# A change to a kernel

A Trainium2 kernel in raw Bass. Each change is traced through the code before it is run; then its result is given, and at the end why.

## The inputs

From the reference program:

~~~python
kernel_name = 'mk_conv_attn_hybrid_d2_conv_nhwc256_r4_ff904c'
~~~

The reference program's inputs, by name, type and shape:

~~~text
x: float32 [2, 16, 16, 64]
L0_conv_in_proj_w: float32 [64, 256]
L0_conv_conv_w: float32 [128, 128, 3, 3]
L0_conv_conv_b: float32 [128]
L0_conv_xproj_w: float32 [192, 128]
L0_conv_dt_w: float32 [4, 128, 16]
L0_conv_dt_b: float32 [4, 128]
L0_conv_A_logs: float32 [4, 128, 16]
L0_conv_Ds: float32 [4, 128]
L0_conv_out_proj_w: float32 [128, 64]
L1_attn_Wq: float32 [64, 64]
L1_attn_bq: float32 [64]
L1_attn_Wk: float32 [64, 64]
L1_attn_bk: float32 [64]
L1_attn_Wv: float32 [64, 64]
L1_attn_bv: float32 [64]
L1_ffn_router_w: float32 [8, 64]
L1_ffn_w1: float32 [8, 682, 64]
L1_ffn_w2: float32 [8, 64, 682]
L1_ffn_w3: float32 [8, 682, 64]
~~~

## The kernel

This version passes the check below. Parts that the changes do not touch are left out, as marked.

~~~python
import concourse.bass as bass
from concourse import mybir
from contextlib import ExitStack
FP32 = mybir.dt.float32
BF16 = mybir.dt.bfloat16
FP32R = mybir.dt.float32r
ALU = mybir.AluOpType
ACT = mybir.ActivationFunctionType
AX = mybir.AxisListType
B, H, W, C = 2, 16, 16, 64
L = H * W
T = B * L
P = 128
NT = T // P
D = 2 * C
N = 16
R = 16
K = 4
G = 32
E = 8
HID = 682
BODY = 4
LAG = 4
PAIRS = E // 2
STEPS = -(-2 * HID // P)
SHARED = HID // P
CUT = HID - SHARED * P
GROUPS = SHARED + 1
# ... lines 29 to 36 stand in the diff
def hybrid_kernel(nc, x_grp, x_chan, x_tok, in_proj, conv_w, conv_b, xproj, dt_wb, a_logs, d_skip,
                  out_proj, w_qkv, w_router, w_up, w_down, out):
    ctx = ExitStack()
    with ctx:
        def sb(name, shape, dt=FP32):
            return ctx.enter_context(nc.sbuf_tensor(name, shape, dt))
        def sem(name):
            return ctx.enter_context(nc.semaphore(name))
        ps = ctx.enter_context(nc.psum_tensor("ps", [P, 8, 512], FP32))
        xg = sb("xg", [B * G, 2 * L])
        xc = sb("xc", [C, T])
        xt = sb("xt", [P, NT, C])
        w_in = sb("w_in", [C, 2 * D])
        w_conv = sb("w_conv", [D, TAPS, D])
# ... lines 51 to 57 stand in the diff
        dsk = sb("dsk", [D, K])
        w_out = sb("w_out", [D, C])
        wqkv = sb("wqkv", [C + 1, 3, C])
        w_rt = sb("w_rt", [C, E])
        wraw = sb("wraw", [2 * C, 2, 2, 2, HID])
        wup = sb("wup", [2 * C, 2, 2, 2, HID], FP32R)
        wdn = sb("wdn", [P, 2, STEPS + 1, C])
        ident = sb("ident", [P, P])
        flip = sb("flip", [D, D])
        sel_row = sb("sel_row", [3 * 2 * N, 2 * N], BF16)
# ... lines 68 to 70 left out
        st_g = sb("st_g", [B * G, 6])
        mr_g = sb("mr_g", [B * G, 2])
        sd_g = sb("sd_g", [B * G, 1])
        mr_c = sb("mr_c", [C, B, 2])
        xn = sb("xn", [C, T])
        xpad = sb("xpad", [D, B, H + 2, W + 2])
# ... lines 77 to 92 stand in the diff
        st = sb("st", [P, NT, 6])
        mv = sb("mv", [P, NT, 2])
        sd = sb("sd", [P, NT])
# ... lines 96 to 123 left out
        key = sb("key", [P, NT, E])
        oh1 = sb("oh1", [P, NT, E])
        oh2 = sb("oh2", [P, NT, E])
# ... lines 127 to 140 stand in the diff
        down_in = [sem(f"down_in{i}") for i in range(2)]
        slot_ready = [sem(f"slot_ready{i}") for i in range(2)]
        w_rounded, fT_kept = (sem(n) for n in ("w_rounded", "fT_kept"))
        stored = sem("stored")
        pool_step = sem("pool_step")
        dve_step = sem("dve_step")
        warm_set = sem("warm_set")
# ... lines 148 to 168 stand in the diff
        y_ready, yg_ready, op_ready = (sem(n) for n in ("y_ready", "yg_ready", "op_ready"))
        var_ready, sdt_ready, tn_ready, tnT_ready, tnT_kept = (
            sem(n) for n in ("var_ready", "sdt_ready", "tn_ready", "tnT_ready", "tnT_kept"))
        qk_ready, v_ready, q_kept, k_kept, v_kept, s_ready, mx_ready, pr_ready = (
            sem(n) for n in ("qk_ready", "v_ready", "q_kept", "k_kept", "v_kept", "s_ready",
                             "mx_ready", "pr_ready"))
        prT_ready, prT_kept_a, prT_kept_d, o_ready = (
            sem(n) for n in ("prT_ready", "prT_kept_a", "prT_kept_d", "o_ready"))
        fT_ready, lo_ready, lsub_ready, le_ready = (
            sem(n) for n in ("fT_ready", "lo_ready", "lsub_ready", "le_ready"))
        acc_set, f_split = sem("acc_set"), sem("f_split")
        up_ready, silu_ready, glu_ready, down_done, y_kept, yT_ready, y_added, res_ready = (
            sem(n) for n in ("up_ready", "silu_ready", "glu_ready", "down_done", "y_kept", "yT_ready",
                             "y_added", "res_ready"))
        def tile_rows(s):
            return min(P, 2 * HID - ORDER[s] * P)
# ... lines 185 to 193 stand in the diff
        def wait(eng, s, value):
# ... lines 195 to 232 stand in the diff
            sp.dma_start(w_rt[:], w_router).then_inc(qkv_in, 16)
            def load_raw(pair):
                for half in range(2):
                    sp.dma_start(wraw[half * C:(half + 1) * C, pair % 2],
                                 w_up[:, pair]).then_inc(raw_in[pair % 2], 16)
            def load_down(pair):
# ... lines 239 to 242 left out
                for dst, src in (
# ... lines 244 to 249 left out
                    sp.dma_start(dst, src).then_inc(down_in[pair % 2], 16)
            sp.wait_ge(shared_zero, 1)
# ... lines 252 to 254 left out
            for pair in range(2, PAIRS):
                sp.wait_ge(slot_ready[pair % 2], splits_through(pair - 2))
                load_raw(pair)
            for pair in range(2, PAIRS):
                sp.wait_ge(down_done, GROUPS * (pair - 1))
                load_down(pair)
            sp.wait_ge(res_ready, 1)
            sp.dma_start(out, res[:]).then_inc(stored, 16)
            sp.wait_ge(stored, 16)
        @block.gpsimd
        def _(pool):
            done = [0]
            def step(ins):
                done[0] += 1
                ins.then_inc(pool_step, 1)
            def wait_steps():
                pool.wait_ge(pool_step, done[0])
# ... lines 272 to 283 left out
            for part in range(3):
                wait_steps()
                step(nc.gpsimd.affine_select(out=sel_row[:], in_=sel_row[:], compare_op=ALU.not_equal, fill=1.0,
                                             base=-2 * N * part, pattern=[[-1, 2 * N]], channel_multiplier=1))
            wait_steps()
            step(nc.gpsimd.affine_select(out=minus[:], in_=minus[:], compare_op=ALU.not_equal, fill=-1.0,
                                         base=0, pattern=[[0, 2], [-1, 6 * N]], channel_multiplier=1))
# ... lines 291 to 297 stand in the diff
                    for copy in range(3):
                        at = col + 2 * N * copy
                        step(nc.gpsimd.tensor_copy(w_rep[:, k, at:at + N], w_xp[:, half, row:row + N]))
            step(nc.gpsimd.memset(band[:], 0.0))
            step(nc.gpsimd.iota(rank[:], pattern=[[-1, E]], base=E, channel_multiplier=0,
                                allow_small_or_imprecise_dtypes=True))
            for sign in (1, -1):
                wait_steps()
                step(nc.gpsimd.affine_select(out=band[:], in_=band[:], compare_op=ALU.is_ge, fill=NEG, base=REACH,
# ... lines 307 to 339 stand in the diff
                    wait(pool, scanned, n + 1)
                    if q % 2 == 0:
# ... lines 342 to 370 stand in the diff
                last = nc.scalar.activation(xpad[:, b, 1:H + 1, 1:W + 1],
                                            ps[:, 0, b * L:(b + 1) * L].rearrange("p (h w) -> p h w", h=H), ACT.Copy)
# ... lines 373 to 442 stand in the diff
            nc.scalar.preload_act_table_set("exp_and_others")
            act.wait_ge(tnT_ready, 2)
            nc.scalar.activation(tnT[0:C, L:T], ps[0:C, 3, 0:L], ACT.Copy).then_inc(tnT_kept, 1)
            act.wait_ge(qk_ready, 1)
            nc.scalar.activation(qT[:], ps[0:C, 0, :], ACT.Copy).then_inc(q_kept, 1)
            act.wait_ge(v_ready, 1)
            nc.scalar.activation(v[:], ps[:, 4, 0:NT * C].rearrange("p (t c) -> p t c", t=NT), ACT.Copy).then_inc(v_kept, 1)
# ... lines 450 to 455 left out
            nc.scalar.activation(prT[:, 2:4], ps[:, 1, :], ACT.Copy).then_inc(prT_kept_a, 1)
            nc.scalar.preload_act_table_set("sqrt_and_others")
            act.wait_ge(var_ready, 2 * NT)
            nc.scalar.activation(sd[:], mv[:, :, 1], ACT.Sqrt, bias=eps[:]).then_inc(sdt_ready, 1)
            nc.scalar.preload_act_table_set("exp_and_others")
            act.wait_ge(fT_ready, 1)
            nc.scalar.activation(fT[:], ps[0:C, 2, :], ACT.Copy).then_inc(fT_kept, 1)
            act.wait_ge(lsub_ready, 1)
            nc.scalar.activation(le[:], lo[:], ACT.Exp).then_inc(le_ready, 1)
            nc.scalar.preload_act_table_set("silu_and_others")
            def keep_pair(pair):
# ... lines 467 to 472 stand in the diff
                    rows = tile_rows(s)
                    act.wait_ge(up_ready, S + 1)
                    wait(act, glu_ready, S - 1)
                    nc.scalar.activation(si[0:rows, S % 2, :], ps[0:rows, BANK_H + 2 * (S % 3), :],
# ... lines 477 to 482 stand in the diff
            done = [0]
            def chain(ins):
# ... lines 485 to 492 stand in the diff
            chain(nc.vector.bn_aggr(mr_g[:], st_g[:]))
            chain(nc.vector.tensor_scalar(mr_g[:, 1:2], mr_g[:, 1:2], 1e-5, None, ALU.add))
            dve.wait_ge(sd_ready, 1)
            nc.vector.reciprocal(mr_g[:, 1:2], sd_g[:]).then_inc(mr_ready, 1)
            dve.wait_ge(mrc_ready, 1)
            nc.vector.tensor_copy(mr_c[:], ps[0:C, 7, 0:2 * B].rearrange("p (b s) -> p b s", b=B)).then_inc(mrc_copied, 1)
            dve.wait_ge(mrc_copied, 1)
            dve.wait_ge(xc_in, 16)
            for b in range(B):
                last = nc.vector.tensor_scalar(xn[:, b * L:(b + 1) * L], xc[:, b * L:(b + 1) * L], mr_c[:, b, 0:1],
# ... lines 503 to 540 stand in the diff
                    dve.wait_ge(b_ready, n + 1)
                    nc.vector.tensor_tensor(driven(q), driven(q), du[:, k % 2, :], ALU.mult).then_inc(b_used, 1)
                def scan(q):
                    n = k * N + BODY * i + q
                    dve.wait_ge(da_ready, n + 1)
                    dve.wait_ge(b_used, n + 1)
                    wait(dve, weighted, n - BODY + 1)
                    nc.vector.tensor_tensor_scan(hs[:, q, :], da[:, q].rearrange("p b l -> p (b l)"),
                                                 driven(q), 0.0, ALU.mult, ALU.add).then_inc(scanned, 1)
                times_b(0)
                for q in range(1, BODY):
# ... lines 552 to 568 stand in the diff
                one = slice(b * L, (b + 1) * L)
                nc.vector.tensor_tensor(yg[:, one], ps[:, BANK_Y, one], zs[:, one], ALU.mult).then_inc(yg_ready, 1)
            dve.wait_ge(op_ready, 1)
            dve.wait_ge(xt_in, 16)
            def over(ap, n):
                return ap.unsqueeze(2).broadcast_to([P, NT, n])
            def layer_norm(src, turn):
                for t in range(NT):
                    last = step(nc.vector.bn_stats(st[:, t, :], src[:, t, :]))
                dve.wait_ge(dve_step, last)
# ... lines 579 to 598 left out
            nc.vector.tensor_copy(tnT[0:C, 0:L], ps[0:C, 1, 0:L]).then_inc(tnT_kept, 1)
            dve.wait_ge(qk_ready, 2)
            for b in range(B):
                nc.vector.tensor_copy(kT[:, b * L:(b + 1) * L], ps[0:C, 2, b * L:(b + 1) * L]).then_inc(k_kept, 1)
            for b in range(B):
# ... lines 604 to 608 left out
                nc.vector.tensor_scalar(nm[:, two], mx[:, two], -(C ** -0.5), None, ALU.mult).then_inc(mx_ready, 1)
# ... lines 610 to 623 left out
            nc.vector.tensor_tensor(fl[:], ps[:, 2, :], fh[:].bitcast(FP32), ALU.subtract).then_inc(f_split, 1)
# ... lines 625 to 627 left out
            nc.vector.tensor_tensor(lo[:], lps, over(g1[:], E), ALU.subtract).then_inc(lsub_ready, 1)
# ... lines 629 to 645 left out
            def gate_step(s):
# ... lines 647 to 660 left out
                elif s == 6:
                    chain(nc.vector.tensor_tensor(pb[:], pb[:], over(g3[:], E), ALU.mult))
                    chain(nc.vector.tensor_tensor(gate[:], oh1[:], pb[:], ALU.mult))
            def add_pair(pair):
                dve.wait_ge(yT_ready, pair + 1)
                g_ap = gate[:, :, 2 * pair:2 * pair + 2].unsqueeze(3).broadcast_to([P, NT, 2, C])
                nc.vector.tensor_tensor(gy[:], ps[:, BANK_O + pair % 2, :].rearrange("p (t e c) -> p t e c", t=NT, e=2),
                                        g_ap, ALU.mult).then_inc(y_added, 1)
                dve.wait_ge(y_added, 2 * pair + 1)
# ... lines 670 to 689 stand in the diff
            nc.vector.tensor_tensor(res[:], t1[:], t2[:], ALU.add).then_inc(res_ready, 1)
        @block.tensor
        def _(pe):
            def keep_warm(count, bank=BANK_WARM):
                for _ in range(count):
                    nc.tensor.matmul(ps[:, bank, :], warm[:, 0:P], warm[:], start=True, stop=True)
            pe.wait_ge(warm_set, 1)
            keep_warm(WARM_UP)
            pe.wait_ge(mr_ready, 1)
            pe.wait_ge(pool_step, 6)
            for b in range(B):
# ... lines 701 to 712 stand in the diff
                last = nc.tensor.matmul(ps[:, 2, :], w_conv[:, tap, :],
# ... lines 714 to 794 stand in the diff
            pe.wait_ge(out_in, 16)
            for t in range(NT):
                pe.wait_ge(yg_ready, t // 2 + 1)
                last = nc.tensor.matmul(ps[:, 0, t * C:(t + 1) * C], yg[:, t * P:(t + 1) * P], w_out[:], start=True, stop=True)
            last.then_inc(op_ready, 1)
            keep_warm(12)
# ... lines 801 to 840 left out
            for t in range(NT):
                pe.wait_ge(tn_ready, B + t // 2 + 1)
# ... lines 843 to 850 left out
            def ups(pair, s):
                S = STEPS * pair + s
                rows, at = tile_rows(s), ORDER[s] * P
                wait(pe, glu_ready, S - 2)
# ... lines 855 to 862 left out
                last.then_inc(up_ready, 1)
            def downs(pair, j):
                pe.wait_ge(glu_ready, STEPS * pair + min(2 * j + 2, STEPS))
                if j == 0:
                    pe.wait_ge(down_in[pair % 2], 16 * 5 * (pair // 2 + 1))
                    wait(pe, y_added, 2 * (pair - 2) + 1)
                    pe.wait_ge(lsub_ready, 1)
                for e in range(2):
                    s = min(2 * j + e, STEPS - 1)
# ... lines 872 to 878 stand in the diff
                for t in range(NT):
                    last = nc.tensor.transpose(ps[:, BANK_O + pair % 2, t * P:(t + 1) * P], ysb[:, t * P:(t + 1) * P],
                                               ident[:])
                last.then_inc(yT_ready, 1)
            for pair in range(PAIRS):
# ... lines 884 to 895 stand in the diff
def kernel(**inputs):
    import numpy as _np
# ... lines 898 to 931 left out
~~~

## The check

Each version is built for the chip and then run in the instruction-level simulator with its race detector on. The run must end, and the outputs must be finite and agree with the reference within bounds. A version can fail by a data race, a semaphore race, a deadlock, NaN or inf, wrong values, a read of memory that it has not written, or a refusal by the build. The simulator fills memory that was never written with NaN and refuses most reads of bytes that still belong to an earlier tile.

## Change 1, to the kernel above

~~~diff
--- before.py
+++ after.py
@@ -29,8 +29,9 @@
 ORDER = [t for j in range(SHARED) for t in (j, SHARED + 1 + j)] + [SHARED]
 TAPS = 9
 WARM_UP = 10
-PIECE_AT = [48, 51, 54, 57]
-ROUND_AT = [(1, 0), (1, 3), (2, 0), (2, 3)]
+GATED = 4 * BODY
+PIECE_AT = [15, 18, 24, 27, 33, 39, 43, 47]
+ROUND_AT = [10, 13, 28, 31]
 REACH = 3
 WIN = P + 4
 NEG = -1.0e30
@@ -51,7 +52,10 @@
         b_conv = sb("b_conv", [D, 1])
         w_xp = sb("w_xp", [D, K // 2, 2 * R + 4 * N])
         w_rep = sb("w_rep", [D, K, 3 * 2 * N])
-        w_dt = sb("w_dt", [2 * R + 1, K, D])
+        w_dt = sb("w_dt", [2 * R, K, D])
+        w_xpT = sb("w_xpT", [2 * R, K // 2, D])
+        w_comb = sb("w_comb", [D, K, D])
+        b_dt = sb("b_dt", [D, K])
         a_log = sb("a_log", [D, K * N])
         a_exp = sb("a_exp", [D, K * N])
         a_neg = sb("a_neg", [D, K * N])
@@ -77,16 +81,16 @@
         zs = sb("zs", [D, T])
         u = sb("u", [D, K, T])
         d_cross = sb("d_cross", [D, K // 2, D])
-        dtr = sb("dtr", [2 * R + 1, K // 2, T])
         bc = sb("bc", [3 * 2 * N, 2, T], BF16)
         minus = sb("minus", [3 * 2 * N, 2 * 3 * 2 * N], BF16)
-        ex = sb("ex", [D, K, T])
-        rd = sb("rd", [D, 3, T])
-        delta = sb("delta", [D, 2, T])
+        left = sb("left", [3 * 2 * N, T])
+        mid = sb("mid", [3 * 2 * N, T], BF16)
+        delta = sb("delta", [D, K, T])
         du = sb("du", [D, 2, T])
         rings = sb("rings", [D, 4, BODY * T])
         da = rings[:, 0].rearrange("p (q b l) -> p q b l", q=BODY, b=B)
         hs, cs, hc = (rings[:, r].rearrange("p (q t) -> p q t", q=BODY) for r in (1, 2, 3))
+        gated = rings[:].rearrange("p r (q t) -> p (r q) t", q=BODY)
         yg = sb("yg", [D, T])
         t1 = sb("t1", [P, NT, C])
         t2 = sb("t2", [P, NT, C])
@@ -127,14 +131,11 @@
         pb2 = sb("pb2", [P, NT, E])
         gate = sb("gate", [P, NT, E])
         si = sb("si", [P, 2, T])
-        gl = sb("gl", [P, 4, T])
         ysb = sb("ysb", [P, T])
-        lg = [si[:, 0], si[:, 1], ysb[:], gl[:, 3]]
         gy = sb("gy", [P, NT, 2, C])
-        above = {1: gy[:].rearrange("p t e c -> p (t e c)"), 2: gl[:, 1], 3: gl[:, 2]}
         acc = sb("acc", [P, NT, 2, C])
         res = sb("res", [P, NT, C])
-        warm = gl[:, 0, 0:T // 2].bitcast(BF16)
+        warm = sb("warm", [P, T], BF16)
         x_in, xc_in, xt_in, win_in, conv_in, prm_in, qkv_in, out_in = (
             sem(n) for n in ("x_in", "xc_in", "xt_in", "win_in", "conv_in", "prm_in", "qkv_in", "out_in"))
         raw_in = [sem(f"raw_in{i}") for i in range(2)]
@@ -148,21 +149,20 @@
         dt_zero = sem("dt_zero")
         shared_zero = sem("shared_zero")
         pad_zero = sem("pad_zero")
-        dtr_set = sem("dtr_set")
-        rounding_ready = sem("rounding_ready")
-        above_kept = sem("above_kept")
+        xp_in, dt_in = sem("xp_in"), sem("dt_in")
+        xpT_ready, xpT_kept, comb_ready, comb_kept = (
+            sem(n) for n in ("xpT_ready", "xpT_kept", "comb_ready", "comb_kept"))
+        left_ready, mid_ready = sem("left_ready"), sem("mid_ready")
         da_zero = sem("da_zero")
-        all_but_ln = sem("all_but_ln")
         sd_ready, mr_ready, mrc_ready, mrc_copied, xn_ready = (
             sem(n) for n in ("sd_ready", "mr_ready", "mrc_ready", "mrc_copied", "xn_ready"))
         flip_ready = sem("flip_ready")
         xi_ready, xi_padded, conv_ready, u_ready, z_done = (
             sem(n) for n in ("xi_ready", "xi_padded", "conv_ready", "u_ready", "z_done"))
-        dtr_ready, dtr_kept, proj_ready, rest_ready, part_kept = (
-            sem(n) for n in ("dtr_ready", "dtr_kept", "proj_ready", "rest_ready", "part_kept"))
+        proj_ready, rest_ready, part_kept = (
+            sem(n) for n in ("proj_ready", "rest_ready", "part_kept"))
         aexp_ready, aneg_ready, diag_ready = (sem(n) for n in ("aexp_ready", "aneg_ready", "diag_ready"))
-        dt_ready, abs_ready, ex_ready, log_ready, delta_ready, du_ready = (
-            sem(n) for n in ("dt_ready", "abs_ready", "ex_ready", "log_ready", "delta_ready", "du_ready"))
+        dt_ready, delta_ready, du_ready = (sem(n) for n in ("dt_ready", "delta_ready", "du_ready"))
         b_ready, b_used, c_ready, c_kept, da_ready, scanned, weighted, summed = (
             sem(n) for n in ("b_ready", "b_used", "c_ready", "c_kept", "da_ready", "scanned",
                              "weighted", "summed"))
@@ -185,9 +185,9 @@
         def groups_through(S):
             return GROUPS * (S // STEPS) + S % STEPS // 2 + 1
         def splits_through(pair):
-            return (len(PIECE_AT) if pair % 2 == 0 else 1) + pair // 2
+            return 4 * (pair // 2 + 1)
         def rounds_through(pair):
-            return 2 * min(pair + 1, 2) + max(pair - 1, 0)
+            return 2 * min(pair + 1, 2) + 4 * max(pair - 1, 0)
         block = ctx.enter_context(nc.Block())
         def driven(q):
             return ps[:, BANKS_IN[q], :]
@@ -195,38 +195,32 @@
             if isinstance(value, int) and value <= 0:
                 return
             eng.wait_ge(s, value)
-        def states_loop(eng, body, written_out=()):
+        def states_loop(body):
             for k in range(K):
-                body(k, 0)
-                if k in written_out:
-                    for i in range(1, N // BODY - 1):
-                        body(k, i)
-                else:
-                    with eng.Fori(1, N // BODY - 1) as i:
-                        body(k, i)
-                body(k, N // BODY - 1)
+                for i in range(N // BODY):
+                    body(k, i)
         BANK_B, BANK_XP, BANK_C, BANK_Y = 0, 2, 4, 6
-        BANKS_DT = (7, 3, 4, 6)
-        BANKS_DTR = (5, 1)
+        BANKS_DT = (7, 3, 4, 5)
         BANKS_IN = (0, 1, 3, 7)
+        BANK_XPT, BANK_COMB = 3, 4
         BANK_WARM = 4
-        PRM_IN = 16 * 7
+        PRM_IN = 16 * 4
         BANK_H, BANK_O = 0, 6
         @block.sync
         def _(sp):
             sp.dma_start(xg[:], x_grp).then_inc(x_in, 16)
             sp.dma_start(xc[:], x_chan).then_inc(xc_in, 16)
             sp.dma_start(w_in[:], in_proj).then_inc(win_in, 16)
+            sp.dma_start(w_xp[:], xproj).then_inc(xp_in, 16)
+            sp.wait_ge(dt_zero, 1)
+            for odd in range(2):
+                sp.dma_start(w_dt[odd * R:(odd + 1) * R].rearrange("r (h o) d -> r h o d", o=2)[:, :, odd],
+                             dt_wb[0:R].rearrange("r (h o) d -> r h o d", o=2)[:, :, odd]).then_inc(dt_in, 16)
             sp.dma_start(w_conv[:], conv_w).then_inc(conv_in, 16)
-            sp.dma_start(w_xp[:], xproj).then_inc(prm_in, 16)
             sp.dma_start(b_conv[:], conv_b).then_inc(prm_in, 16)
             sp.dma_start(a_log[:], a_logs).then_inc(prm_in, 16)
             sp.dma_start(dsk[:], d_skip).then_inc(prm_in, 16)
-            sp.wait_ge(dt_zero, 1)
-            for odd in range(2):
-                sp.dma_start(w_dt[odd * R:(odd + 1) * R].rearrange("r (h o) d -> r h o d", o=2)[:, :, odd],
-                             dt_wb[0:R].rearrange("r (h o) d -> r h o d", o=2)[:, :, odd]).then_inc(prm_in, 16)
-            sp.dma_start(w_dt[2 * R:2 * R + 1], dt_wb[R:R + 1]).then_inc(prm_in, 16)
+            sp.dma_start(b_dt[:], dt_wb[R].rearrange("k d -> d k"), allow_slow_non_contiguous=True).then_inc(prm_in, 16)
             sp.dma_start(xt[:], x_tok).then_inc(xt_in, 16)
             sp.dma_start(w_out[:], out_proj).then_inc(out_in, 16)
             sp.dma_start(wqkv[:], w_qkv).then_inc(qkv_in, 16)
@@ -291,7 +285,7 @@
             wait_steps()
             step(nc.gpsimd.affine_select(out=minus[:], in_=minus[:], compare_op=ALU.is_ge, fill=0.0,
                                          base=-2 * N, pattern=[[-2 * N, 2], [0, 6 * N]], channel_multiplier=1))
-            pool.wait_ge(prm_in, PRM_IN)
+            pool.wait_ge(xp_in, 16)
             for k in range(K):
                 half, odd = k // 2, k % 2
                 for col, row in [(0, 2 * R + N * odd), (N, 2 * R + 2 * N + N * odd)]:
@@ -307,33 +301,16 @@
                                              pattern=[[sign * (L - WIN - P), 2], [sign, WIN]], channel_multiplier=-sign))
             step(nc.gpsimd.memset(pr[:], 0.0))
             step(nc.gpsimd.memset(eps[:], 1e-5))
-            for k in range(1, K):
-                pool.wait_ge(ex_ready, k + 1)
-                if k == 3:
-                    pool.wait_ge(delta_ready, 1)
-                nc.gpsimd.tensor_scalar(rd[:, k % 3, :], ex[:, k, :], 1.0, -1.0, ALU.add, ALU.add).then_inc(rounding_ready, 1)
-                pool.wait_ge(rounding_ready, 2 * k - 1)
-                nc.gpsimd.tensor_tensor(rd[:, k % 3, :], ex[:, k, :], rd[:, k % 3, :], ALU.subtract).then_inc(rounding_ready, 1)
-            def prepare(k, part):
-                rounding = rd[:, k % 3, :]
-                if part == 0:
-                    pool.wait_ge(rounding_ready, 2 * k)
-                    pool.wait_ge(above_kept, len(above))
-                    nc.gpsimd.tensor_tensor(rounding, above[k], rounding, ALU.add).then_inc(all_but_ln, 1)
-                elif part == 1:
-                    pool.wait_ge(all_but_ln, k)
-                    pool.wait_ge(log_ready, k + 1)
-                    nc.gpsimd.tensor_tensor(delta[:, k % 2, :], rounding, lg[k], ALU.add).then_inc(delta_ready, 1)
-                elif part == 2:
-                    pool.wait_ge(delta_ready, k + 1)
-                    pool.wait_ge(u_ready, K)
-                    nc.gpsimd.tensor_tensor(du[:, k % 2, :], delta[:, k % 2, :], u[:, k, :], ALU.mult).then_inc(du_ready, 1)
-            def low_piece(piece, n):
+            def times_u(k):
+                pool.wait_ge(delta_ready, k + 1)
+                pool.wait_ge(u_ready, (1, 3, 2, 4)[k])
+                nc.gpsimd.tensor_tensor(du[:, k % 2, :], delta[:, k, :], u[:, k, :], ALU.mult).then_inc(du_ready, 1)
+            def low_piece(pair, piece, n):
                 pool.wait_ge(weighted, n + 1)
-                pool.wait_ge(w_rounded, rounds_through(0))
-                low = (slice(C, 2 * C), 0, piece // 2, piece % 2)
-                nc.gpsimd.tensor_tensor(wup[low], wraw[low], wup[low].bitcast(FP32), ALU.subtract).then_inc(slot_ready[0], 1)
-                pool.wait_ge(slot_ready[0], piece + 1)
+                pool.wait_ge(w_rounded, rounds_through(pair))
+                low = (slice(C, 2 * C), pair, piece // 2, piece % 2)
+                nc.gpsimd.tensor_tensor(wup[low], wraw[low], wup[low].bitcast(FP32), ALU.subtract).then_inc(slot_ready[pair], 1)
+                pool.wait_ge(slot_ready[pair], piece + 1)
             def body(k, i):
                 for q in range(BODY):
                     n = k * N + BODY * i + q
@@ -342,29 +319,20 @@
                         wait(pool, c_kept, k * N // 2 + BODY // 2 * i + q // 2 + 1)
                     wait(pool, summed, n - BODY + 1)
                     nc.gpsimd.tensor_tensor(hc[:, q], hs[:, q], cs[:, q], ALU.mult).then_inc(weighted, 1)
-                    if k + 1 < K and isinstance(i, int) and i == 0:
-                        prepare(k + 1, q)
-                    if isinstance(n, int) and n in PIECE_AT:
-                        low_piece(PIECE_AT.index(n), n)
-            states_loop(nc.gpsimd, body, written_out=(K - 1,))
-            pool.wait_ge(weighted, K * N)
-            pool.wait_ge(up_ready, 1)
-            for pair in range(1, PAIRS):
-                if pair >= 2:
-                    pool.wait_ge(raw_in[pair % 2], 32 * (pair // 2 + 1))
-                    pool.wait_ge(up_ready, STEPS * (pair - 1))
-                    nc.gpsimd.tensor_copy(wup[:, pair % 2], wraw[:, pair % 2]).then_inc(w_rounded, 1)
-                pool.wait_ge(w_rounded, rounds_through(pair))
-                nc.gpsimd.tensor_tensor(wup[C:2 * C, pair % 2], wraw[C:2 * C, pair % 2],
-                                        wup[C:2 * C, pair % 2].bitcast(FP32), ALU.subtract
-                                        ).then_inc(slot_ready[pair % 2], 1)
-                pool.wait_ge(slot_ready[pair % 2], splits_through(pair))
+                    if n in (5, N + 5, 2 * N + 4):
+                        times_u(k + 1)
+                    elif n in PIECE_AT:
+                        low_piece(PIECE_AT.index(n) // 4, PIECE_AT.index(n) % 4, n)
+            times_u(0)
+            states_loop(body)
         @block.scalar
         def _(act):
             nc.scalar.preload_act_table_set("sqrt_and_others")
             act.wait_ge(dve_step, 3)
             nc.scalar.activation(sd_g[:], mr_g[:, 1:2], ACT.Sqrt).then_inc(sd_ready, 1)
             nc.scalar.preload_act_table_set("silu_and_others")
+            act.wait_ge(xpT_ready, K // 2)
+            nc.scalar.activation(w_xpT[:].rearrange("r h c -> r (h c)"), ps[0:2 * R, BANK_XPT, 0:K // 2 * D], ACT.Copy).then_inc(xpT_kept, 1)
             act.wait_ge(xi_ready, 1)
             act.wait_ge(pad_zero, 1)
             for b in range(B):
@@ -373,70 +341,64 @@
                 last.then_inc(xi_padded, 1)
             act.wait_ge(xi_ready, 2)
             nc.scalar.activation(zs[:], ps[:, 1, :], ACT.Silu).then_inc(z_done, 1)
+            nc.scalar.preload_act_table_set("exp_and_others")
             act.wait_ge(prm_in, PRM_IN)
+            nc.scalar.activation(a_exp[:], a_log[:], ACT.Exp).then_inc(aexp_ready, 1)
+            nc.scalar.preload_act_table_set("silu_and_others")
             act.wait_ge(conv_ready, 1)
             nc.scalar.activation(u[:, 0, :], ps[:, 2, :], ACT.Silu, bias=b_conv[:]).then_inc(u_ready, 1)
             def by_columns(ap, inner):
                 return ap.rearrange(f"p (b {inner}) -> p b w h", b=B, h=H, w=W)
             nc.scalar.activation(by_columns(u[:, 2, :], "w h"), by_columns(ps[:, 2, :], "h w"), ACT.Silu,
                                  bias=b_conv[:]).then_inc(u_ready, 1)
-            nc.scalar.preload_act_table_set("exp_and_others")
-            nc.scalar.activation(a_exp[:], a_log[:], ACT.Exp).then_inc(aexp_ready, 1)
-            def keep_dtr(half):
-                act.wait_ge(dtr_ready, half + 1)
-                nc.scalar.activation(dtr[0:2 * R, half, :], ps[0:2 * R, BANKS_DTR[half], :], ACT.Copy).then_inc(dtr_kept, 1)
             def keep_part(k, part):
-                if isinstance(part, int) and part == 0:
+                if part == 0:
                     act.wait_ge(proj_ready, k + 1)
                 else:
                     act.wait_ge(rest_ready, 2 * k + part)
-                nc.scalar.activation(bc[:, k % 2, :], ps[0:6 * N, BANK_XP if k else BANK_B, :], ACT.Copy).then_inc(part_kept, 1)
-            def exp_part(k):
-                act.wait_ge(abs_ready, k + 1)
-                nc.scalar.activation(ex[:, k, :], ex[:, k, :], ACT.Exp, scale=-1.0).then_inc(ex_ready, 1)
-            keep_dtr(0)
-            keep_part(0, 0)
-            keep_dtr(1)
-            exp_part(0)
-            keep_part(0, 1)
-            for k in range(1, K):
-                exp_part(k)
-                if k == 2:
-                    keep_part(0, 2)
-            nc.scalar.preload_act_table_set("natural_log")
+                nc.scalar.activation(bc[:, k % 2, :], ps[0:6 * N, BANK_XP, :], ACT.Copy).then_inc(part_kept, 1)
+            def softplus(k):
+                act.wait_ge(dt_ready, k + 1)
+                nc.scalar.activation(delta[:, k, :], ps[:, BANKS_DT[k], :], ACT.Softplus, bias=b_dt[:, k:k + 1]).then_inc(delta_ready, 1)
+            def keep_flipped(k):
+                act.wait_ge(flip_ready, (k + 1) // 2)
+                nc.scalar.activation(u[:, k, :], ps[:, BANK_XP, :], ACT.Copy).then_inc(u_ready, 1)
+            nc.scalar.preload_act_table_set("softplus")
             for k in range(K):
-                act.wait_ge(ex_ready, k + 1)
-                nc.scalar.activation(lg[k], ex[:, k, :], ACT.Ln, bias=1.0).then_inc(log_ready, 1)
-            act.wait_ge(u_ready, 3)
-            nc.scalar.activation(by_columns(u[:, 3, :], "w h"), by_columns(ps[:, BANK_XP, :], "h w"),
-                                 ACT.Copy).then_inc(u_ready, 1)
+                softplus(k)
             nc.scalar.preload_act_table_set("exp_and_others")
             def body(k, i):
-                if isinstance(i, int) and i == 0:
+                if i == 0:
                     act.wait_ge(delta_ready, k + 1)
                 for q in range(BODY):
                     n = k * N + BODY * i + q
                     wait(act, scanned, n - BODY + 1)
                     col = BODY * i + q
                     nc.scalar.activation(da[:, q, :, 1:L],
-                                         delta[:, k % 2, :].rearrange("p (b l) -> p b l", b=B)[:, :, 1:L], ACT.Exp,
-                                         scale=a_neg[:, bass.ds(k * N + col, 1)]).then_inc(da_ready, 1)
+                                         delta[:, k, :].rearrange("p (b l) -> p b l", b=B)[:, :, 1:L], ACT.Exp,
+                                         scale=a_neg[:, k * N + col:k * N + col + 1]).then_inc(da_ready, 1)
                     if q % 2:
                         g = k * N // 2 + BODY // 2 * i + q // 2
                         two = slice(q - 1, q + 1)
                         act.wait_ge(c_ready, g + 1)
                         wait(act, weighted, k * N + BODY * i + q - BODY + 1)
                         nc.scalar.activation(cs[:, two], ps[:, BANK_C:BANK_C + 2, :], ACT.Copy).then_inc(c_kept, 1)
-                    if q == 2 and k + 1 < K and not (isinstance(i, int) and i == N // BODY - 1):
-                        keep_part(k + 1, i)
-                    if q == 1 and (k, i if isinstance(i, int) else None) in ROUND_AT:
-                        half = ROUND_AT.index((k, i))
+                    if n in (1, N + 3):
+                        keep_flipped(2 * k + 1)
+                    elif n in (4, 6, 8):
+                        keep_part(1, (n - 4) // 2)
+                    elif n in (N + 5, N + 7, N + 9):
+                        keep_part(2, (n - N - 5) // 2)
+                    elif n in (2 * N + 4, 2 * N + 6, 2 * N + 8):
+                        keep_part(3, (n - 2 * N - 4) // 2)
+                    if n in ROUND_AT:
+                        half = ROUND_AT.index(n)
                         act.wait_ge(raw_in[half // 2], 32)
                         nc.scalar.activation(wup[:, half // 2, half % 2], wraw[:, half // 2, half % 2],
                                              ACT.Copy).then_inc(w_rounded, 1)
             act.wait_ge(aneg_ready, 1)
             act.wait_ge(da_zero, 1)
-            states_loop(nc.scalar, body)
+            states_loop(body)
             nc.scalar.preload_act_table_set("sqrt_and_others")
             act.wait_ge(var_ready, NT)
             nc.scalar.activation(sd[:], mv[:, :, 1], ACT.Sqrt, bias=eps[:]).then_inc(sdt_ready, 1)
@@ -467,6 +429,11 @@
                 act.wait_ge(down_done, GROUPS * (pair + 1))
                 wait(act, yT_ready, pair)
                 nc.scalar.activation(ysb[:], ps[:, BANK_O + pair % 2, :], ACT.Copy).then_inc(y_kept, 1)
+            def round_piece(pair, piece):
+                act.wait_ge(raw_in[pair % 2], 64)
+                act.wait_ge(up_ready, STEPS * (pair - 1))
+                part = (slice(0, 2 * C), pair % 2, piece // 2, piece % 2)
+                nc.scalar.activation(wup[part], wraw[part], ACT.Copy).then_inc(w_rounded, 1)
             for pair in range(PAIRS):
                 for s in range(STEPS):
                     S = STEPS * pair + s
@@ -477,6 +444,8 @@
                                          ACT.Silu).then_inc(silu_ready, 1)
                     if pair and s == 3:
                         keep_pair(pair - 1)
+                    if 0 < pair < PAIRS - 1 and s < 4:
+                        round_piece(pair + 1, s)
             keep_pair(PAIRS - 1)
         @block.vector
         def _(dve):
@@ -485,8 +454,8 @@
                 done[0] += 1
                 ins.then_inc(dve_step, 1)
                 dve.wait_ge(dve_step, done[0])
-            nc.vector.memset(gl[:, 0, 0:T // 2], 0.0).then_inc(warm_set, 1)
-            nc.vector.memset(w_dt[0:2 * R], 0.0).then_inc(dt_zero, 1)
+            nc.vector.memset(warm[:], 0.0).then_inc(warm_set, 1)
+            nc.vector.memset(w_dt[:], 0.0).then_inc(dt_zero, 1)
             nc.vector.memset(xpad[:], 0.0).then_inc(pad_zero, 1)
             dve.wait_ge(x_in, 16)
             chain(nc.vector.bn_stats(st_g[:], xg[:]))
@@ -503,38 +472,22 @@
                                                mr_c[:, b, 1:2], ALU.subtract, ALU.mult)
                 last.then_inc(xn_ready, 1)
             nc.vector.memset(wdn[:, :, SHARED:SHARED + 2, :], 0.0).then_inc(shared_zero, 1)
-            nc.vector.memset(dtr[2 * R:2 * R + 1], 1.0).then_inc(dtr_set, 1)
             nc.vector.memset(da[:, :, :, 0:1], 0.0).then_inc(da_zero, 1)
             nc.vector.memset(tnT[C:C + 1, :], 1.0).then_inc(tnT_kept, 1)
+            dve.wait_ge(comb_ready, K // 2)
+            nc.vector.tensor_copy(w_comb[:].rearrange("c k d -> c (k d)"), ps[:, BANK_COMB, :]).then_inc(comb_kept, 1)
             dve.wait_ge(prm_in, PRM_IN)
             dve.wait_ge(pool_step, 8)
             for half in range(K // 2):
                 chain(nc.vector.tensor_scalar(d_cross[:, half, :], ident[:], dsk[:, 2 * half:2 * half + 1], None, ALU.mult))
                 nc.vector.scalar_tensor_tensor(d_cross[:, half, :], flip[:], dsk[:, 2 * half + 1:2 * half + 2],
                                                d_cross[:, half, :], ALU.mult, ALU.add).then_inc(diag_ready, 1)
-            dve.wait_ge(aexp_ready, 1)
-            nc.vector.tensor_scalar(a_neg[:], a_exp[:], -1.0, None, ALU.mult).then_inc(aneg_ready, 1)
             def step(ins):
                 done[0] += 1
                 ins.then_inc(dve_step, 1)
                 return done[0]
-            def prepare_first():
-                rounding = rd[:, 0, :]
-                dve.wait_ge(ex_ready, 1)
-                chain(nc.vector.tensor_scalar(rounding, ex[:, 0, :], 1.0, -1.0, ALU.add, ALU.add))
-                chain(nc.vector.tensor_tensor(rounding, ex[:, 0, :], rounding, ALU.subtract))
-                mark = step(nc.vector.scalar_tensor_tensor(rounding, ps[:, BANKS_DT[0], :], 0.0, rounding, ALU.max, ALU.add))
-                keep_above(2)
-                dve.wait_ge(flip_ready, 1)
-                nc.vector.tensor_copy(u[:, 1, :], ps[:, BANK_XP, :]).then_inc(u_ready, 1)
-                dve.wait_ge(dve_step, mark)
-                dve.wait_ge(log_ready, 1)
-                nc.vector.tensor_tensor(delta[:, 0, :], rounding, lg[0], ALU.add).then_inc(delta_ready, 1)
-                dve.wait_ge(delta_ready, 1)
-                dve.wait_ge(u_ready, 1)
-                nc.vector.tensor_tensor(du[:, 0, :], delta[:, 0, :], u[:, 0, :], ALU.mult).then_inc(du_ready, 1)
             def body(k, i):
-                if isinstance(i, int) and i == 0:
+                if i == 0:
                     dve.wait_ge(du_ready, k + 1)
                 def times_b(q):
                     n = k * N + BODY * i + q
@@ -552,17 +505,18 @@
                     times_b(q)
                     scan(q - 1)
                 scan(BODY - 1)
-            for k in range(K):
-                dve.wait_ge(dt_ready, k + 1)
-                nc.vector.tensor_scalar(ex[:, k, :].bitcast(mybir.dt.int32),
-                                        ps[:, BANKS_DT[k], :].bitcast(mybir.dt.int32), 0x7FFFFFFF, None,
-                                        ALU.bitwise_and).then_inc(abs_ready, 1)
-            def keep_above(k):
-                nc.vector.tensor_scalar(above[k], ps[:, BANKS_DT[k], :], 0.0, None, ALU.max).then_inc(above_kept, 1)
-            keep_above(3)
-            prepare_first()
-            keep_above(1)
-            states_loop(nc.vector, body)
+            dve.wait_ge(aexp_ready, 1)
+            nc.vector.tensor_scalar(a_neg[:], a_exp[:], -1.0, None, ALU.mult).then_inc(aneg_ready, 1)
+            dve.wait_ge(proj_ready, 1)
+            nc.vector.tensor_copy(bc[:, 0, :], ps[0:6 * N, BANK_B, :]).then_inc(part_kept, 1)
+            dve.wait_ge(part_kept, 1)
+            nc.vector.tensor_tensor(left[:], ps[0:6 * N, BANK_B, :], bc[:, 0, :], ALU.subtract).then_inc(left_ready, 1)
+            dve.wait_ge(left_ready, 1)
+            nc.vector.tensor_copy(mid[4 * N:6 * N], left[4 * N:6 * N]).then_inc(mid_ready, 1)
+            nc.vector.tensor_copy(bc[2 * N:4 * N, 0, :], left[2 * N:4 * N]).then_inc(part_kept, 1)
+            dve.wait_ge(mid_ready, 1)
+            nc.vector.tensor_tensor(bc[4 * N:6 * N, 0, :], left[4 * N:6 * N], mid[4 * N:6 * N], ALU.subtract).then_inc(part_kept, 1)
+            states_loop(body)
             dve.wait_ge(y_ready, 1)
             dve.wait_ge(z_done, 1)
             for b in range(B):
@@ -670,20 +624,26 @@
                 if pair < PAIRS - 1:
                     nc.vector.tensor_tensor(acc[:], acc[:], gy[:], ALU.add).then_inc(y_added, 1)
                     dve.wait_ge(y_added, 2 * pair + 2)
+            def low_piece(pair, piece):
+                dve.wait_ge(w_rounded, rounds_through(pair - 1) + piece + 1)
+                low = (slice(C, 2 * C), pair % 2, piece // 2, piece % 2)
+                nc.vector.tensor_tensor(wup[low], wraw[low], wup[low].bitcast(FP32), ALU.subtract).then_inc(slot_ready[pair % 2], 1)
             dve.wait_ge(acc_set, 2)
             for pair in range(PAIRS):
                 for s in range(STEPS):
                     S = STEPS * pair + s
                     rows = tile_rows(s)
                     dve.wait_ge(silu_ready, S + 1)
-                    if S >= 4:
-                        dve.wait_ge(down_done, groups_through(S - 4))
-                    nc.vector.tensor_tensor(gl[0:rows, S % 4, :], ps[0:rows, BANK_H + 2 * (S % 3) + 1, :],
+                    if S >= GATED:
+                        dve.wait_ge(down_done, groups_through(S - GATED))
+                    nc.vector.tensor_tensor(gated[0:rows, S % GATED, :], ps[0:rows, BANK_H + 2 * (S % 3) + 1, :],
                                             si[0:rows, S % 2, :], ALU.mult).then_inc(glu_ready, 1)
                     if pair == 0:
                         gate_step(s)
                     elif s == 5:
                         add_pair(pair - 1)
+                    elif pair < PAIRS - 1 and 6 <= s < 10:
+                        low_piece(pair + 1, s - 6)
             chain(nc.vector.tensor_tensor(t1[:], acc[:, :, 0, :], acc[:, :, 1, :], ALU.add))
             add_pair(PAIRS - 1)
             chain(nc.vector.tensor_tensor(t2[:], gy[:, :, 0, :], gy[:, :, 1, :], ALU.add))
@@ -701,12 +661,21 @@
                 last = nc.tensor.matmul(ps[0:C, 7, 2 * b:2 * b + 2], sel_grp[:, b].rearrange("p g c -> p (g c)"),
                                         mr_g[:], start=True, stop=True)
             last.then_inc(mrc_ready, 1)
+            pe.wait_ge(xp_in, 16)
+            for half in range(K // 2):
+                nc.tensor.transpose(ps[0:2 * R, BANK_XPT, half * D:(half + 1) * D], w_xp[:, half, 0:2 * R], ident[:]).then_inc(xpT_ready, 1)
             keep_warm(2)
             pe.wait_ge(xn_ready, B)
             pe.wait_ge(win_in, 16)
             for half in range(2):
                 nc.tensor.matmul(ps[:, half, :], w_in[:, half * D:(half + 1) * D], xn[:], start=True,
                                  stop=True).then_inc(xi_ready, 1)
+            pe.wait_ge(dt_in, 32)
+            pe.wait_ge(xpT_kept, 1)
+            for half in range(K // 2):
+                nc.tensor.matmul(ps[:, BANK_COMB, 2 * half * D:2 * (half + 1) * D], w_xpT[:, half, :],
+                                 w_dt[:, 2 * half:2 * half + 2, :].rearrange("r k d -> r (k d)"), start=True,
+                                 stop=True).then_inc(comb_ready, 1)
             pe.wait_ge(xi_padded, B)
             pe.wait_ge(conv_in, 16)
             for tap in range(TAPS):
@@ -714,81 +683,78 @@
                                         xpad[:, :, tap // 3:tap // 3 + H, tap % 3:tap % 3 + W],
                                         start=(tap == 0), stop=(tap == TAPS - 1))
             last.then_inc(conv_ready, 1)
-            def dt_rows(half):
-                nc.tensor.matmul(ps[0:2 * R, BANKS_DTR[half], :], w_xp[:, half, 0:2 * R], u[:, 2 * half, :], start=True,
-                                 stop=True).then_inc(dtr_ready, 1)
             def project(k):
                 nc.tensor.matmul(ps[0:6 * N, BANK_XP if k else BANK_B, :], w_rep[:, k, :], u[:, 2 * (k // 2), :], start=True,
                                  stop=True).then_inc(proj_ready, 1)
             def take_off(k, part):
                 pe.wait_ge(part_kept, 3 * k + part)
-                nc.tensor.matmul(ps[0:6 * N, BANK_XP if k else BANK_B, :], minus[:, bass.ds(6 * N * part - 6 * N, 6 * N)],
+                nc.tensor.matmul(ps[0:6 * N, BANK_XP if k else BANK_B, :], minus[:, 6 * N * (part - 1):6 * N * part],
                                  bc[:, k % 2, :], start=False, stop=True, skip_group_check=True).then_inc(rest_ready, 1)
             def dt_product(k):
-                nc.tensor.matmul(ps[:, BANKS_DT[k], :], w_dt[:, k, :], dtr[:, k // 2, :], start=True,
+                nc.tensor.matmul(ps[:, BANKS_DT[k], :], w_comb[:, k, :], u[:, 2 * (k // 2), :], start=True,
                                  stop=True).then_inc(dt_ready, 1)
             def skip(half):
                 nc.tensor.matmul(ps[:, BANK_Y, :], d_cross[:, half, :], u[:, 2 * half, :], start=(half == 0), stop=False)
             def sum_state(q, n):
                 wait(pe, weighted, n + 1)
-                last_state = isinstance(n, int) and n == K * N - 1
+                last_state = n == K * N - 1
                 nc.tensor.matmul(ps[:, BANK_Y, :], ident[:], hc[:, q % BODY, :], start=False,
                                  stop=last_state).then_inc(y_ready if last_state else summed, 1)
             def body(k, i):
-                peeled = i if isinstance(i, int) else None
-                if peeled == 0:
+                if i == 0:
                     pe.wait_ge(part_kept, 3 * (k + 1))
                 for q in range(BODY):
                     n = k * N + BODY * i + q
-                    if k == 0 and peeled == 0 and q == 2:
-                        pe.wait_ge(above_kept, len(above))
+                    if n == 0:
+                        pe.wait_ge(delta_ready, K)
                     wait(pe, scanned, n - BODY + 1)
                     nc.tensor.matmul(driven(q),
-                                     sel_row[:, bass.ds(BODY * i + q, 1)].broadcast_to([6 * N, D]),
+                                     sel_row[:, BODY * i + q:BODY * i + q + 1].broadcast_to([6 * N, D]),
                                      bc[:, k % 2, :], start=True, stop=True).then_inc(b_ready, 1)
                     if q % 2 == 0:
                         wait(pe, c_kept, k * N // 2 + BODY // 2 * i + q // 2)
                         for p in (q, q + 1):
                             last = nc.tensor.matmul(ps[:, BANK_C + p % 2, :],
-                                                    sel_row[:, bass.ds(N + BODY * i + p, 1)].broadcast_to([6 * N, D]),
+                                                    sel_row[:, N + BODY * i + p:N + BODY * i + p + 1].broadcast_to([6 * N, D]),
                                                     bc[:, k % 2, :], start=True, stop=True)
                         last.then_inc(c_ready, 1)
-                    if not (isinstance(n, int) and n < LAG):
+                    if n >= LAG:
                         sum_state(q - LAG, n - LAG)
-                    if q == 1 and k + 1 < K:
-                        if peeled == 0:
-                            if k == 0:
-                                pe.wait_ge(delta_ready, 1)
-                                keep_warm(5, BANKS_DT[0])
-                                pe.wait_ge(u_ready, K)
-                            project(k + 1)
-                        elif peeled is None:
-                            take_off(k + 1, i)
+                    if n == 2:
+                        skip(1)
+                    elif n == 3:
+                        pe.wait_ge(u_ready, 3)
+                        project(1)
+                    elif n in (5, 7):
+                        take_off(1, (n - 3) // 2)
+                    elif n == N + 1:
+                        flip_channels(1)
+                    elif n == N + 4:
+                        pe.wait_ge(u_ready, K)
+                        project(2)
+                    elif n in (N + 6, N + 8):
+                        take_off(2, (n - N - 4) // 2)
+                    elif n == 2 * N + 2:
+                        project(3)
+                    elif n in (2 * N + 5, 2 * N + 7):
+                        take_off(3, (n - 2 * N - 3) // 2)
+            def flip_channels(half):
+                nc.tensor.matmul(ps[:, BANK_XP, :], flip[:], u[:, 2 * half, :], start=True, stop=True).then_inc(flip_ready, 1)
             pe.wait_ge(u_ready, 1)
-            pe.wait_ge(prm_in, PRM_IN)
-            dt_rows(0)
+            pe.wait_ge(comb_kept, 1)
+            pe.wait_ge(mrc_copied, 1)
+            dt_product(0)
+            dt_product(1)
             pe.wait_ge(pool_step, 13 + 6 * K)
             project(0)
             pe.wait_ge(u_ready, 2)
+            dt_product(2)
+            dt_product(3)
+            flip_channels(0)
             pe.wait_ge(z_done, 1)
-            dt_rows(1)
-            pe.wait_ge(dtr_kept, 1)
-            pe.wait_ge(dtr_set, 1)
-            pe.wait_ge(mrc_copied, 1)
-            dt_product(0)
-            dt_product(1)
-            pe.wait_ge(dtr_kept, 2)
-            dt_product(2)
-            take_off(0, 1)
-            dt_product(3)
-            take_off(0, 2)
             pe.wait_ge(diag_ready, K // 2)
-            nc.tensor.matmul(ps[:, BANK_XP, :], flip[:], u[:, 0, :], start=True, stop=True).then_inc(flip_ready, 1)
-            pe.wait_ge(above_kept, 1)
             skip(0)
-            skip(1)
-            pe.wait_ge(above_kept, 2)
-            states_loop(nc.tensor, body)
+            states_loop(body)
             for n in range(K * N - LAG, K * N):
                 sum_state(n, n)
             keep_warm(3)
@@ -872,7 +838,7 @@
                     rows = tile_rows(s)
                     tile = SHARED + e if s == STEPS - 1 else ORDER[s] + e
                     last = nc.tensor.matmul(ps[e * C:(e + 1) * C, BANK_O + pair % 2, :], wdn[0:rows, pair % 2, tile, :],
-                                            gl[0:rows, (STEPS * pair + s) % 4, :], start=(j == 0), stop=(j == GROUPS - 1))
+                                            gated[0:rows, (STEPS * pair + s) % GATED, :], start=(j == 0), stop=(j == GROUPS - 1))
                 last.then_inc(down_done, 1)
             def turn_pair(pair):
                 pe.wait_ge(y_kept, pair + 1)
@@ -884,12 +850,16 @@
                 pe.wait_ge(slot_ready[pair % 2], splits_through(pair))
                 for s in range(STEPS):
                     ups(pair, s)
-                    if s >= 3 and s % 2:
-                        downs(pair, (s - 3) // 2)
-                    if pair and s < 2:
-                        downs(pair - 1, GROUPS - 2 + s)
+                    if pair and s == 1:
+                        for j in range(GROUPS // 2, GROUPS):
+                            downs(pair - 1, j)
                     if pair and s == 4:
                         turn_pair(pair - 1)
+                    if s == 7:
+                        for j in range(GROUPS // 2):
+                            downs(pair, j)
+                    if pair == PAIRS - 1 and s == 9:
+                        downs(pair, GROUPS // 2)
             downs(PAIRS - 1, GROUPS - 2)
             downs(PAIRS - 1, GROUPS - 1)
             turn_pair(PAIRS - 1)
~~~

### Trace

1. Hunks in order.
- Constants: `PIECE_AT` gets 8 entries, `ROUND_AT` becomes flat numbers, and `GATED = 16` is new.
- SBUF: `w_dt` loses its bias row. `w_xpT`, `w_comb`, `b_dt`, `left`, `mid` and a separate `warm` are new; `dtr`, `ex`, `rd` and `gl` go. `delta` is K deep and `gated` aliases `rings`.
- Semaphores: the dtr, abs, log and rounding ones go. `xp_in`, `dt_in`, `xpT_*`, `comb_*`, `left_ready` and `mid_ready` arrive.
- Counts: `splits_through` and `rounds_through` change. `states_loop` is fully unrolled.
- Banks: `BANKS_DT = (7, 3, 4, 5)`, `BANK_XPT = 3`, `BANK_COMB = 4`. `PRM_IN` becomes 64.
- Sync: xproj and dt loads move earlier, and a bias load is added.
- Pool: softplus rounding goes; `times_u` and `low_piece` for two pairs come in.
- Scalar: `Softplus` straight from PSUM, `keep_flipped`, a new schedule of `keep_part`, and `round_piece`.
- Vector: the part split of k = 0 moves here, along with later low pieces.
- Tensor: transposes, the combined weight, dt products from `u`, a new schedule of `project`/`take_off`/`flip_channels`, and regrouped downs.

2. Input counts. `prm_in` now receives b_conv, a_log, dsk and b_dt: 4 × 16 = 64 = `PRM_IN`. `xp_in` gets one load (16). `dt_in` gets two loads and PE waits for 32, the full sum of both, so no partial landing can meet it. `w_dt` is zeroed under `dt_zero`, which SP waits for before loading. These close.

3. Combined weight. PE transposes `w_xp[:, half, 0:2 * R]` into bank 3, columns 0..127 and 128..255. ACT waits `xpT_ready` 2 and copies 256 columns to `w_xpT`. PE waits `xpT_kept` 1 and `dt_in` 32, then writes bank 4 as two matmuls of 256 columns each. Does the second `start=True` harm the first? By the Trainium skill's PSUM page it clears bits, not data, and nothing later accumulates onto those columns. DVE waits `comb_ready` 2 and copies 512 columns. `keep_warm(2)` on bank 4 is issued earlier on PE, whose matmuls complete in program order. No fault here.

4. Bank reuse before the loop. `dt_product(0)` writes bank 7, whose statistics were copied under `mrc_copied` 1. `dt_product(1)` writes bank 3, released by `xpT_kept`. `dt_product(2)` writes bank 4, released by `comb_kept` 1. `dt_product(3)` writes bank 5. `project(0)` writes bank 0 after `xi_padded` B. `flip_channels(0)` writes bank 2 after `u_ready` 2, when both Silu reads of the convolution have finished. At n = 0 PE waits `delta_ready` K, which frees 7, 3, 4 and 5, and `part_kept` 3, which frees bank 0. Bank 1 is freed by `z_done`.

5. The k = 0 split on DVE. `bc[:, 0, :]` is copied: `part_kept` 1. `left` is the bank minus that copy, after waiting for `part_kept` 1. After `left_ready` 1, `mid[64:96]` is written, then `bc[32:64]`: `part_kept` 2. After `mid_ready`, `bc[64:96]`: `part_kept` 3. Start partitions agree within each instruction, 32 with 32 and 64 with 64. So `part_kept` reaches 3 for k = 0 without ACT, and without any `take_off(0, ...)`.

6. That raises a question: which waits went with the removed `take_off(0, 1)` and `take_off(0, 2)`? Each call ended in `.then_inc(rest_ready, 1)`. Formerly `rest_ready` stood at 2 when k = 1 began. In the new PE code the only calls of `take_off` are `take_off(1, (n - 3) // 2)`, `take_off(2, (n - N - 4) // 2)` and `take_off(3, (n - 2 * N - 3) // 2)`. The DVE lines that took over k = 0 increment `part_kept`, `left_ready` and `mid_ready`, never `rest_ready`. So `rest_ready` starts k = 1 at 0 and can reach only 6 over the whole kernel.

7. The consumer: `keep_part` still says `act.wait_ge(rest_ready, 2 * k + part)` for a nonzero part. For k = 1, part 1 that is 3; for k = 3, part 2 it would be 8. Trace by n:
- n = 1, ACT: `keep_flipped(1)` waits `flip_ready` 1, then `u_ready` becomes 3.
- n = 3, PE: waits `u_ready` 3, `project(1)` into bank 2, `proj_ready` 2.
- n = 4, ACT: `keep_part(1, 0)` waits `proj_ready` 2, copies `bc[:, 1]`, `part_kept` 4.
- n = 5, PE: `take_off(1, 1)` waits `part_kept` 3 * 1 + 1 = 4, met; `rest_ready` becomes 1.
- n = 6, ACT: `(6 - 4) // 2 = 1`, `keep_part(1, 1)` waits `rest_ready` >= 3. The value is 1.
- n = 7, PE: `(7 - 3) // 2 = 2`, `take_off(1, 2)` waits `part_kept` >= 5. The value is 4, and the fifth increment is the one `keep_part(1, 1)` would post.

Even if PE got through, `rest_ready` would be 2, still short of 3. The next increments are at n = N + 6 on PE, far behind in its program. ACT and PE therefore wait on each other for ever.

8. Could an unseen line supply the two increments? `rest_ready` belongs to this projection. The PE state-loop lines are all printed, and PE lines 801 to 840 come after the loop, so they could not run before n = 7 on that queue. The ACT and Vector loop lines hidden from the diff (none between these waits) offer nothing. The printed DVE preamble of the loop has no such increment.

9. Does something fail before n = 6? ACT's first trips: `delta_ready` 1 is met by its own softplus. At n = 1, `c_ready` 1 comes from PE at n = 0. At n = 5, `c_ready` 3 comes from PE at n = 4. Pool's `times_u(0)` waits `delta_ready` 1 and `u_ready` 1 and gives `du_ready` 1, on which DVE's body starts. `times_u(1)` at n = 5 waits `u_ready` 3, the flipped copy. `skip(1)` at n = 2 reads `u[:, 2]`, covered by `u_ready` 2, and its d_cross half by `diag_ready` 2. `part_kept` has two incrementing engines, but ACT's first follows `proj_ready` 2, which follows PE's wait for `part_kept` 3, so they are ordered. No race appears on this stretch.

10. Remaining places, briefly. `PIECE_AT` starts at 15 and `ROUND_AT` at 10, both after the stall. `gated` aliasing `rings` and the expert loop lie after the state loop and are not reached. Operand legality of `Softplus` with its `[D, 1]` bias fits the Trainium skill's account of ACTIVATE taking PSUM input and a per-partition bias. Whether the set name "softplus" and `allow_slow_non_contiguous` are accepted the Trainium skill does not say.

11. Weighing: the one certain fault is the stale offset in `act.wait_ge(rest_ready, 2 * k + part)` after both k = 0 increments were removed. It holds on every schedule and is met at n = 6 of the first k. Nothing earlier was found to race or misread. The forecast is a hang: ACT at `rest_ready` >= 3, PE at `part_kept` >= 5, and DVE, Pool and SP behind them.

Verdict before the run: it deadlocks (chance of passing: 3 in 100).

### Result

The version failed with a data race.

~~~text
RaceCondition: Single-core race (core 0)
READ(ident) without proper synchronization with prior op WRITE(ident) which is Pool instruction #12, but this READ is only synchronized with Pool instructions through #11.
Prior Instruction I-115 :  PL TensorScalarAffineSelect out=[dt.float32@ident_set:[[128, 128], [1, 128]]] in=[R[Pool_val_1065353216_116], dt.float32@ident_set:[[128, 128], [1, 128]]] base=0 pattern=[[-1, 128]] channel_multiplier=1 compare_op=AluOpType.not_equal fill_value=nan  update:S[pool_step]++1
Current Instruction I-1642 :  PE Matmult wait:S[xp_in]>=16 out=[dt.float32@ps_set+1536:[[4096, 32], [1, 128]]] in=[dt.float32@ident_set:[[128, 128], [1, 128]], dt.float32@w_xp_set:[[192, 128], [1, 32]]] start_tensor_calc=True stop_tensor_calc=True is_transpose=True tile_size=(128, 32) tile_position=(0, 0)  update:S[xpT_ready]++1
~~~

## Trying a fix

The message names a PE read of `ident`, transpose I-1642, ordered behind Pool only through instruction #11, while #12, `affine_select` I-115, still writes it. PE has passed `pe.wait_ge(pool_step, 6)`; the new `pe.wait_ge(xp_in, 16)` covers only `w_xp`. The change's early transposes into `BANK_XPT` set this off. DVE waits for `pool_step` 8 before reading `ident` and `flip`, so PE needs a completed step past 6, likely 7; 8 follows the printed bound. Step 6 of the trace found a separate slip: the change removed both k = 0 `take_off` calls, so `take_off(k, part)` brings `rest_ready` to 2 * (k - 1) + part, while `keep_part` waits for 2 * k + part. That count needs the same offset.

~~~diff
--- before.py
+++ after.py
@@ -356,5 +356,5 @@
                     act.wait_ge(proj_ready, k + 1)
                 else:
-                    act.wait_ge(rest_ready, 2 * k + part)
+                    act.wait_ge(rest_ready, 2 * (k - 1) + part)
                 nc.scalar.activation(bc[:, k % 2, :], ps[0:6 * N, BANK_XP, :], ACT.Copy).then_inc(part_kept, 1)
             def softplus(k):
@@ -662,4 +662,5 @@
                                         mr_g[:], start=True, stop=True)
             last.then_inc(mrc_ready, 1)
+            pe.wait_ge(pool_step, 8)
             pe.wait_ge(xp_in, 16)
             for half in range(K // 2):
~~~

Waiting for `pool_step` 8 puts both transposes behind the finished `ident`; no printed Pool wait before that step depends on PE. The new `rest_ready` counts are 1 to 6, matching the six `take_off` calls, and the PE/ACT exchange then closes for each k. The expert counts also close on recount. The remaining risk is a left-out line, the Softplus values, or an ordering after the loop that the early race hid. Chance of passing: 82 in 100.

The patched version passed the check.

The pass confirms the two hunks together. Neither was tested alone, and the patched version was not run on a chip. Both cure their faults: the wait orders `ident` before its new reader, and the count asks only for posts that `take_off` makes. The "likely 7" of the try follows from the message: `pool_step` 6 covers Pool through #11, and #12, the next instruction, posts the seventh step. So 8 also makes the transposes wait for one Pool step that they do not need. The rest of the change stays.

## Why change 1 failed

The rule is the checker's: a read needs a wait or an explicit drain that covers the write of every operand. The architecture page of the Trainium skill agrees that engines run independently and that unsynchronised access to one memory is a real hazard. A chip could thus transpose through an unfinished identity; whether its timing would do so is not run.

In the kernel before the change, PE's printed `ident` reads came later, as in `sum_state`, behind `pe.wait_ge(pool_step, 13 + 6 * K)` and `diag_ready`, which DVE posts after `dve.wait_ge(pool_step, 8)`.

The second rule concerns counts: a wait for at least a count has to ask for no more than can be posted before it, so when posts are removed, each later threshold falls by as many. Before the change the two k = 0 posts were part of the count in `2 * k + part`.

The trace in hindsight. Step 3 went wrong. It traced `xpT_ready`, `xpT_kept`, `comb_ready` and the banks, yet never asked who writes the third operand, `ident[:]`, and closed with "No fault here". The printed code held the warning: PE's last Pool wait was `pool_step, 6`, whereas DVE asks for `pool_step, 8` before its own `ident` and `flip` reads. Step 11's "Nothing earlier was found to race or misread" inherits the omission.

The deadlock of steps 6 to 8 survives a recount: `take_off` posts 6 in all, and `keep_part(1, 1)` asks for 3 when the value is 1. It was reached only in argument: the race stopped the run, so the hang is not run. The patched version does not have it, since `2 * (k - 1) + part` asks for 1 there and at most 6 at k = 3. Step 11 was wrong to call it the one certain fault and to forecast a hang: the race comes well before the state loop, and the trace had not found it.

To carry over. When a change adds an early matmul or transpose, check every operand, the constant identity included, against the count its engine has already waited for. A semaphore wait for one input's DMA, issued by an engine that has not waited for Pool, says nothing about a constant that Pool builds. When a change removes increments, recount every threshold that included them.
